# Idle-time matmuls on the tensor engine inside the edge aggregation loop, with their constant operand and PSUM placement

A Trainium2 kernel in raw Bass, reviewed for correctness before it was run.

## The reference

~~~python
import numpy as np
import jax
import jax.numpy as jnp
def _softmax(x, axis=-1):
    return jax.nn.softmax(x, axis=axis)
def _gelu(x):
    return jax.nn.gelu(x, approximate=True)
def _silu(x):
    return jax.nn.silu(x)
def _sigmoid(x):
    return jax.nn.sigmoid(x)
def _layernorm(x, axis=-1, eps=1e-05):
    m = jnp.mean(x, axis=axis, keepdims=True)
    v = jnp.var(x, axis=axis, keepdims=True)
    return (x - m) / jnp.sqrt(v + eps)
def _scatter_add(tgt, idx, src, axis=0):
    return tgt.at[idx].add(src)
def _segment_sum(src, seg, n):
    return jax.ops.segment_sum(src, seg, n)
kernel_name = 'mk_gnn_resnorm_d4_gnn_r16_e3bad9'
def setup_inputs(seed: int=0):
    np.random.seed(seed)
    _w = jnp.asarray
    def _rec_inputs():
        import jax
        import jax.numpy as jnp
        _gk = jax.random.key(seed)
        x = -0.0002117 + 1 * jax.random.normal(jax.random.fold_in(_gk, 1), (3125, 256), jnp.float32)
        src = jax.random.randint(jax.random.fold_in(_gk, 2), (100000,), 0, 3125, jnp.int32)
        dst = jax.random.randint(jax.random.fold_in(_gk, 3), (100000,), 0, 3125, jnp.int32)
        _o = jnp.argsort(dst, stable=True)
        src = src[_o]
        dst = dst[_o]
        edge_type_8 = jax.random.randint(jax.random.fold_in(_gk, 13), (100000,), 0, 8, jnp.int32)
        edge_weight = jax.random.uniform(jax.random.fold_in(_gk, 14), (100000,), jnp.float32, 0.0, 0.999998)
        edge_weight_n2 = jax.random.uniform(jax.random.fold_in(_gk, 15), (100000,), jnp.float32, 0.0, 0.999998)
        return (x, src, dst, edge_type_8, edge_weight, edge_weight_n2)
    x, src, dst, edge_type_8, edge_weight, edge_weight_n2 = _rec_inputs()
    def _L0_gnn_setup():
        import jax, jax.numpy as jnp
        import numpy as np
        N_NODES = 6250
        N_EDGES = 50000
        DIM = 256
        EPS = 1e-05
        key = jax.random.key(seed)
        ks = jax.random.split(key, 12)
        H = DIM
        s = 1.0 / np.sqrt(H)
        s2 = 1.0 / np.sqrt(2 * H)
        return {'feat': jax.random.normal(ks[0], (N_NODES, DIM), dtype=jnp.float32), 'src': jax.random.randint(ks[1], (N_EDGES,), 0, N_NODES, dtype=jnp.int32), 'dst': jax.random.randint(ks[2], (N_EDGES,), 0, N_NODES, dtype=jnp.int32), 'iw': jax.random.uniform(ks[3], (N_EDGES,), dtype=jnp.float32), 'ow': jax.random.uniform(ks[4], (N_EDGES,), dtype=jnp.float32), 'gamma': jnp.ones((DIM,), jnp.float32), 'beta': jnp.zeros((DIM,), jnp.float32), 'W_in': jax.random.uniform(ks[5], (H, H), jnp.float32, -s, s), 'b_in': jax.random.uniform(ks[6], (H,), jnp.float32, -s, s), 'W_out': jax.random.uniform(ks[7], (H, H), jnp.float32, -s, s), 'b_out': jax.random.uniform(ks[8], (H,), jnp.float32, -s, s), 'W_x2i': jax.random.uniform(ks[9], (2 * H, 2 * H), jnp.float32, -s2, s2), 'b_x2i': jax.random.uniform(ks[10], (2 * H,), jnp.float32, -s2, s2), 'W_h2h': jax.random.uniform(ks[11], (H, 2 * H), jnp.float32, -s, s)}
    _L0_gnn_all = _L0_gnn_setup()
    _L0_gnn_in = {k: v for k, v in _L0_gnn_all.items() if k in ('gamma', 'beta', 'W_in', 'b_in', 'W_out', 'b_out', 'W_x2i', 'b_x2i', 'W_h2h')}
    del _L0_gnn_all
    def _L1_gnn_setup():
        import jax, jax.numpy as jnp
        import numpy as np
        N_NODES = 1250
        N_EDGES = 20000
        IN_DIM = 256
        OUT_DIM = 256
        NUM_RELS = 8
        NUM_BASES = 4
        key = jax.random.key(seed)
        k = jax.random.split(key, 7)
        return {'h': jax.random.normal(k[0], (N_NODES, IN_DIM), dtype=jnp.float32), 'basis': jax.random.normal(k[1], (NUM_BASES, IN_DIM, OUT_DIM), dtype=jnp.float32) * (6.0 / (IN_DIM + OUT_DIM)) ** 0.5, 'w_comp': jax.random.normal(k[2], (NUM_RELS, NUM_BASES), dtype=jnp.float32), 'bias': jax.random.normal(k[3], (OUT_DIM,), dtype=jnp.float32) * 0.01, 'src': jax.random.randint(k[4], (N_EDGES,), 0, N_NODES, dtype=jnp.int32), 'dst': jax.random.randint(k[5], (N_EDGES,), 0, N_NODES, dtype=jnp.int32), 'etype': jax.random.randint(k[6], (N_EDGES,), 0, NUM_RELS, dtype=jnp.int32)}
    _L1_gnn_all = _L1_gnn_setup()
    _L1_gnn_in = {k: v for k, v in _L1_gnn_all.items() if k in ('basis', 'w_comp', 'bias')}
    del _L1_gnn_all
    def _L2_gnn_setup():
        import jax, jax.numpy as jnp
        import numpy as np
        C = 1.0
        SQC = 1.0
        MIN_NORM = 1e-15
        PROJ_EPS = 0.004
        def _norm(x):
            return jnp.clip(jnp.linalg.norm(x, axis=-1, keepdims=True), MIN_NORM)
        def logmap0(x):
            n = _norm(x)
            return jnp.arctanh(jnp.minimum(SQC * n, 1.0 - 1e-07)) * x / (SQC * n)
        def expmap0(u):
            n = _norm(u)
            return jnp.tanh(SQC * n) * u / (SQC * n)
        def proj(x):
            n = _norm(x)
            maxn = (1.0 - PROJ_EPS) / SQC
            return jnp.where(n > maxn, x / n * maxn, x)
        def mobius_add(x, y):
            x2 = jnp.sum(x * x, -1, keepdims=True)
            y2 = jnp.sum(y * y, -1, keepdims=True)
            xy = jnp.sum(x * y, -1, keepdims=True)
            num = (1.0 + 2.0 * C * xy + C * y2) * x + (1.0 - C * x2) * y
            den = 1.0 + 2.0 * C * xy + C * C * x2 * y2
            return num / jnp.clip(den, MIN_NORM)
        N, E, DIN, H, DH = (3125, 50000, 256, 4, 64)
        key = jax.random.key(seed)
        k1, k2, k3, k4, k5, k6, k7 = jax.random.split(key, 7)
        x = proj(0.01 * jax.random.normal(k1, (N, DIN), jnp.float32))
        src = jax.random.randint(k2, (E,), 0, N)
        off = jax.random.randint(k3, (E,), 1, N)
        dst = (src + off) % N
        edge_index = jnp.stack([src, dst]).astype(jnp.int64)
        glorot = float(np.sqrt(2.0 / (DIN + H * DH)))
        W = glorot * jax.random.normal(k4, (H * DH, DIN), jnp.float32)
        b_lin = 0.01 * jax.random.normal(k5, (H * DH,), jnp.float32)
        ga = float(np.sqrt(6.0 / (1 + 2 * DH)))
        att = jax.random.uniform(k6, (H, 2 * DH), jnp.float32, -ga, ga)
        b_conv = jnp.zeros((H * DH,), jnp.float32)
        return {'x': x, 'edge_index': edge_index, 'W': W, 'b_lin': b_lin, 'att': att, 'b_conv': b_conv}
    _L2_gnn_all = _L2_gnn_setup()
    _L2_gnn_in = {k: v for k, v in _L2_gnn_all.items() if k in ('W', 'b_lin', 'att', 'b_conv')}
    del _L2_gnn_all
    def _L3_gnn_setup():
        import jax, jax.numpy as jnp
        import numpy as np
        N_NODES = 3125
        N_EDGES = 50000
        D_IN = 256
        D_OUT = 256
        N_REL = 8
        key = jax.random.key(seed)
        k_x, k_ei, k_et, k_w = jax.random.split(key, 4)
        x = jax.random.normal(k_x, (N_NODES, D_IN), dtype=jnp.float32)
        edge_index = jax.random.randint(k_ei, (2, N_EDGES), 0, N_NODES, dtype=jnp.int32)
        edge_type = jax.random.randint(k_et, (N_EDGES,), 0, N_REL, dtype=jnp.int32)
        limit = float(np.sqrt(6.0 / (D_IN + D_OUT)))
        weight = jax.random.uniform(k_w, (N_REL, D_IN, D_OUT), dtype=jnp.float32, minval=-limit, maxval=limit)
        bias = jnp.zeros((D_OUT,), dtype=jnp.float32)
        return {'x': x, 'edge_index': edge_index, 'edge_type': edge_type, 'weight': weight, 'bias': bias}
    _L3_gnn_all = _L3_gnn_setup()
    _L3_gnn_in = {k: v for k, v in _L3_gnn_all.items() if k in ('weight', 'bias')}
    del _L3_gnn_all
    return {'x': x, 'src': src, 'dst': dst, 'edge_type_8': edge_type_8, 'edge_weight': edge_weight, 'edge_weight_n2': edge_weight_n2, 'L0_gnn_gamma': _L0_gnn_in['gamma'], 'L0_gnn_beta': _L0_gnn_in['beta'], 'L0_gnn_W_in': _L0_gnn_in['W_in'], 'L0_gnn_b_in': _L0_gnn_in['b_in'], 'L0_gnn_W_out': _L0_gnn_in['W_out'], 'L0_gnn_b_out': _L0_gnn_in['b_out'], 'L0_gnn_W_x2i': _L0_gnn_in['W_x2i'], 'L0_gnn_b_x2i': _L0_gnn_in['b_x2i'], 'L0_gnn_W_h2h': _L0_gnn_in['W_h2h'], 'L1_gnn_basis': _L1_gnn_in['basis'], 'L1_gnn_w_comp': _L1_gnn_in['w_comp'], 'L1_gnn_bias': _L1_gnn_in['bias'], 'L2_gnn_W': _L2_gnn_in['W'], 'L2_gnn_b_lin': _L2_gnn_in['b_lin'], 'L2_gnn_att': _L2_gnn_in['att'], 'L2_gnn_b_conv': _L2_gnn_in['b_conv'], 'L3_gnn_weight': _L3_gnn_in['weight'], 'L3_gnn_bias': _L3_gnn_in['bias']}
def reference(x, src, dst, edge_type_8, edge_weight, edge_weight_n2, L0_gnn_gamma, L0_gnn_beta, L0_gnn_W_in, L0_gnn_b_in, L0_gnn_W_out, L0_gnn_b_out, L0_gnn_W_x2i, L0_gnn_b_x2i, L0_gnn_W_h2h, L1_gnn_basis, L1_gnn_w_comp, L1_gnn_bias, L2_gnn_W, L2_gnn_b_lin, L2_gnn_att, L2_gnn_b_conv, L3_gnn_weight, L3_gnn_bias):
    import jax
    import jax.numpy as jnp
    def _L0_gnn_ref(feat, src, dst, iw, ow, gamma, beta, W_in, b_in, W_out, b_out, W_x2i, b_x2i, W_h2h):
        import jax, jax.numpy as jnp
        import numpy as np
        N_NODES = 6250
        N_EDGES = 50000
        DIM = 256
        EPS = 1e-05
        N = feat.shape[0]
        num_steps = 1
        mean = jnp.mean(feat, axis=0)
        var = jnp.var(feat, axis=0)
        h = (feat - mean) * jax.lax.rsqrt(var + EPS) * gamma + beta
        for _ in range(num_steps):
            feat_in = h @ W_in + b_in
            feat_out = h @ W_out + b_out
            a_in = jax.ops.segment_sum(feat_in[src] * iw[:, None], dst, num_segments=N)
            a_out = jax.ops.segment_sum(feat_out[dst] * ow[:, None], src, num_segments=N)
            a = jnp.concatenate((a_in, a_out), axis=1)
            xi = a @ W_x2i + b_x2i
            hh = h @ W_h2h
            i_i, i_n = jnp.split(xi, 2, axis=1)
            h_i, h_n = jnp.split(hh, 2, axis=1)
            input_gate = jax.nn.sigmoid(i_i + h_i)
            new_gate = jnp.tanh(i_n + h_n)
            h = new_gate + input_gate * (h - new_gate)
        return h
    def _L1_gnn_ref(h, basis, w_comp, bias, src, dst, etype):
        import jax, jax.numpy as jnp
        import numpy as np
        N_NODES = 1250
        N_EDGES = 20000
        IN_DIM = 256
        OUT_DIM = 256
        NUM_RELS = 8
        NUM_BASES = 4
        in_dim, out_dim = (h.shape[1], basis.shape[2])
        num_rels = w_comp.shape[0]
        wr = basis.reshape(in_dim, NUM_BASES, out_dim)
        weight = jnp.einsum('rb,ibo->iro', w_comp, wr)
        weight = weight.reshape(num_rels, in_dim, out_dim)
        t = jnp.einsum('nd,rdo->rno', h, weight)
        msg = t[etype, src]
        agg = jax.ops.segment_sum(msg, dst, num_segments=h.shape[0])
        return jax.nn.relu(agg + bias)
    def _L2_gnn_ref(x, edge_index, W, b_lin, att, b_conv):
        import jax, jax.numpy as jnp
        import numpy as np
        C = 1.0
        SQC = 1.0
        MIN_NORM = 1e-15
        PROJ_EPS = 0.004
        def _norm(x):
            return jnp.clip(jnp.linalg.norm(x, axis=-1, keepdims=True), MIN_NORM)
        def logmap0(x):
            n = _norm(x)
            return jnp.arctanh(jnp.minimum(SQC * n, 1.0 - 1e-07)) * x / (SQC * n)
        def expmap0(u):
            n = _norm(u)
            return jnp.tanh(SQC * n) * u / (SQC * n)
        def proj(x):
            n = _norm(x)
            maxn = (1.0 - PROJ_EPS) / SQC
            return jnp.where(n > maxn, x / n * maxn, x)
        def mobius_add(x, y):
            x2 = jnp.sum(x * x, -1, keepdims=True)
            y2 = jnp.sum(y * y, -1, keepdims=True)
            xy = jnp.sum(x * y, -1, keepdims=True)
            num = (1.0 + 2.0 * C * xy + C * y2) * x + (1.0 - C * x2) * y
            den = 1.0 + 2.0 * C * xy + C * C * x2 * y2
            return num / jnp.clip(den, MIN_NORM)
        N, E, DIN, H, DH = (3125, 50000, 256, 4, 64)
        n = x.shape[0]
        xh = proj(expmap0(logmap0(x) @ W.T))
        hb = proj(expmap0(b_lin[None, :]))
        xh = proj(mobius_add(xh, hb))
        loop = jnp.arange(n)
        src = jnp.concatenate([edge_index[0], loop])
        dst = jnp.concatenate([edge_index[1], loop])
        logx = logmap0(xh).reshape(H, n, DH)
        s_i = jnp.einsum('hnd,hd->nh', logx, att[:, :DH])
        s_j = jnp.einsum('hnd,hd->nh', logx, att[:, DH:])
        alpha = jax.nn.leaky_relu(s_i[dst] + s_j[src], 0.2)
        m = jax.ops.segment_max(alpha, dst, num_segments=n)
        a = jnp.exp(alpha - m[dst])
        ssum = jax.ops.segment_sum(a, dst, num_segments=n)
        a = a / jnp.clip(ssum[dst], MIN_NORM)
        xj = jnp.take(logx, src, axis=1).transpose(1, 0, 2)
        out = jax.ops.segment_sum(xj * a[:, :, None], dst, num_segments=n)
        out = out.transpose(1, 0, 2).reshape(n, H * DH) + b_conv
        out = jax.nn.relu(out)
        return proj(expmap0(out))
    def _L3_gnn_ref(x, edge_index, edge_type, weight, bias):
        import jax, jax.numpy as jnp
        import numpy as np
        N_NODES = 3125
        N_EDGES = 50000
        D_IN = 256
        D_OUT = 256
        N_REL = 8
        num_nodes = x.shape[0]
        row, col = (edge_index[0], edge_index[1])
        xt = jnp.einsum('ni,rio->rno', x, weight)
        messages = xt[edge_type, col]
        out = jax.ops.segment_sum(messages, row, num_segments=num_nodes)
        return jax.nn.relu(out + bias)
    edge_index = jnp.stack([src, dst])
    x = _layernorm(x + _L0_gnn_ref(x, src, dst, edge_weight, edge_weight_n2, L0_gnn_gamma, L0_gnn_beta, L0_gnn_W_in, L0_gnn_b_in, L0_gnn_W_out, L0_gnn_b_out, L0_gnn_W_x2i, L0_gnn_b_x2i, L0_gnn_W_h2h), axis=-1)
    x = _layernorm(x + _L1_gnn_ref(x, L1_gnn_basis, L1_gnn_w_comp, L1_gnn_bias, src, dst, edge_type_8), axis=-1)
    x = _layernorm(x + _L2_gnn_ref(x, edge_index, L2_gnn_W, L2_gnn_b_lin, L2_gnn_att, L2_gnn_b_conv), axis=-1)
    x = _layernorm(x + _L3_gnn_ref(x, edge_index, edge_type_8, L3_gnn_weight, L3_gnn_bias), axis=-1)
    return x
_drawn_inputs = setup_inputs
def setup_inputs(seed=0):
    import zlib
    import numpy as np
    out = dict(_drawn_inputs(seed))
    spreads = {'L0_gnn_gamma': (1.0, 0.2),
     'L0_gnn_beta': (0.0, 0.1),
     'L2_gnn_b_conv': (0.0, 0.1),
     'L3_gnn_bias': (0.0, 0.435)}
    factors = {'L1_gnn_bias': 55.709, 'L2_gnn_b_lin': 64.0, 'L2_gnn_att': 8.0}
    for name, (base, spread) in spreads.items():
        noise = np.random.default_rng([zlib.crc32(name.encode()), seed]).standard_normal(out[name].shape)
        drawn = base * np.exp(spread * noise) if base else spread * noise
        out[name] = jnp.asarray(drawn.astype(out[name].dtype))
    for name, factor in factors.items():
        out[name] = (out[name] * factor).astype(out[name].dtype)
    return out
~~~

## The kernel before

This version passed the check below.

Parts that the change does not touch are left out, as marked.

~~~python
from contextlib import ExitStack
import numpy as np
import concourse.bass as bass
from concourse import mybir
F32 = mybir.dt.float32
BF16 = mybir.dt.bfloat16
I32 = mybir.dt.int32
I16 = mybir.dt.int16
ALU = mybir.AluOpType
ACT = mybir.ActivationFunctionType
AX = mybir.AxisListType
P = 128
N = 3125
E = 100000
D = 256
R = 8
NB = 4
H = 4
DH = D // H
T = -(-N // P)
NP = T * P
LAST = N - (T - 1) * P
BUCKETS = T + 1
B32 = 32
GRP = 4
RING = 4
BODY = GRP * RING
EC = -(-E // (P * BODY)) * BODY
EH = EC // 2
PAIRS = -(-E // (2 * P)) + T
CH = -(-2 * PAIRS // BODY) * BODY
CHP = -(-(P * EC + BUCKETS * (2 * P - 1)) // (2 * P)) * 2 + GRP
LOOPS = CH // BODY
EPS = 1e-5
MAXN = 1.0 - 0.004
LARGEST = float(np.float32(1.0 - 1e-7))
STEP = 2.0 ** 100
class Count:
    def __init__(self, eng, sem):
        self.eng, self.sem, self.n, self.base, self.k = eng, sem, 0, None, 0
    def step(self, ins):
        ins.then_inc(self.sem, 1)
        if self.base is None:
            self.n += 1
        else:
            self.k += 1
    def value(self):
        return self.n if self.base is None else self.base + self.k
    def wait(self, but=0):
        self.eng.wait_ge(self.sem, self.value() - but)
    def enter(self, i, per):
        assert self.base is None or self.k == self.per, (self.k, self.per)
        self.base, self.k, self.per = i * per + self.n, 0, per
    def leave(self, count):
        assert self.k == self.per, (self.k, self.per)
        self.n, self.base = self.n + count * self.per, None
class Mem:
    def __init__(self, nc, ctx, tag):
        self.nc, self.ctx, self.tag, self.sems = nc, ctx, tag, []
        ctx.callback(self.clear)
    def clear(self):
        if self.sems:
            self.nc.clear_and_free_semaphores(self.sems)
            self.nc.all_engine_barrier()
    def sb(self, name, shape, dt=F32):
        return self.ctx.enter_context(self.nc.sbuf_tensor(f"{self.tag}_{name}", shape, dt))
    def ps(self, name, shape, dt=F32):
        return self.ctx.enter_context(self.nc.psum_tensor(f"{self.tag}_{name}", shape, dt))
    def sem(self, name):
        self.sems.append(self.nc.alloc_semaphore(f"{self.tag}_{name}"))
        return self.sems[-1]
class Shared:
    pass
def make_constants(nc, g):
    with ExitStack() as ctx:
        m = Mem(nc, ctx, "const")
        made = m.sem("made")
        nums = m.sb("nums", [P, CHP], I32)
        pair_nums = m.sb("pair_nums", [P, CHP // 2], I32)
        block = ctx.enter_context(nc.Block())
        @block.gpsimd
        def _(pool):
            nc.gpsimd.iota(nums[:], [[1, CHP]], base=0, channel_multiplier=0).then_inc(made, 1)
            nc.gpsimd.iota(pair_nums[:], [[2 * P, CHP // 2]], base=0, channel_multiplier=0).then_inc(made, 1)
            nc.gpsimd.memset(g.ident[:], 0.0).then_inc(made, 1)
            nc.gpsimd.memset(g.earlier[:], 1.0).then_inc(made, 1)
            nc.gpsimd.memset(g.ones_b[:], 1.0)
            nc.gpsimd.memset(g.ones_f[:], 1.0)
            pool.wait_ge(made, 4)
            nc.gpsimd.tensor_copy(g.iota[:], nums[:])
            nc.gpsimd.tensor_copy(g.pair_start[:], pair_nums[:])
            nc.gpsimd.tensor_copy(g.iota_b[:], nums[:, 0:P])
            nc.gpsimd.affine_select(out=g.ident[:], in_=g.ident[:], compare_op=ALU.not_equal, fill=1.0,
                                    base=0, pattern=[[-1, P]], channel_multiplier=1).then_inc(made, 1)
            pool.wait_ge(made, 5)
            nc.gpsimd.tensor_copy(g.ident_b[:], g.ident[:])
            nc.gpsimd.affine_select(out=g.earlier[:], in_=g.earlier[:], compare_op=ALU.is_gt, fill=0.0,
                                    base=0, pattern=[[1, P]], channel_multiplier=-1)
def sort_edges(nc, g, a, h_dram):
    src, dst, etype, w_in, w_out = (a[n] for n in ("src", "dst", "edge_type_8", "edge_weight", "edge_weight_n2"))
    rec_dram = [nc.dram_tensor(f"records_by_{k}", (P * CHP, 4), F32) for k in ("dst", "src")]
    with ExitStack() as ctx:
        m = Mem(nc, ctx, "sort")
        e_end = [m.sb("e_dst", [P, EC], I32), m.sb("e_src", [P, EC], I32)]
        e_type = m.sb("e_type", [P, EC], I32)
        e_w = [m.sb("e_w_in", [P, EC]), m.sb("e_w_out", [P, EC])]
        empty = g.tmp.rearrange("p t d -> p (t d)")[:, 0:CHP * 4].rearrange("p (c w) -> p c w", w=4)
        records = [g.acc[:].rearrange("p t d -> p (t d)")[:, k * EC * 4:(k + 1) * EC * 4]
                   .rearrange("p (c w) -> p c w", w=4) for k in range(2)]
        place = [m.sb(f"place_{k}", [P, EC], I32) for k in range(2)]
        early = g.rec[1][:].rearrange("p c w -> p (c w)")
        tile_no, local = early[:, 0:EC].bitcast(I32), early[:, EC:2 * EC].bitcast(I32)
        running, rest_of = early[0:B32, 2 * EC:3 * EC], early[0:B32, 3 * EC:4 * EC]
        tile_b = m.sb("tile_b", [P, EC], BF16)
        in_h = (T * D * 2) // EC
        hots_h = g.big[:, 0:T * D].bitcast(BF16)[:, 0:in_h * EC].rearrange("p (b c) -> p b c", c=EC)
        hots_own = m.sb("hots", [P, BUCKETS - in_h, EC], BF16)
        hot_of = [hots_h[:, b, :] if b < in_h else hots_own[:, b - in_h, :] for b in range(BUCKETS)]
        row_of = m.sb("row_of", [P, 2 * B32 - 1], BF16)
        pick = m.sb("pick", [3 * B32, BUCKETS, P], BF16)
        below = m.sb("below", [B32, B32])
        zeros = m.sb("zeros", [B32, EH])
        middle = m.sb("middle", [B32, EC], BF16)
        parts = m.sb("parts", [3 * B32, EC], BF16)
        sizes = m.sb("sizes", [B32, 3])
        sizes_i = m.sb("sizes_i", [B32, 2], I32)
        passed = m.sb("passed", [B32, CHP // 2], BF16)
        spare = g.tmp.rearrange("p t d -> p (t d)")[:, CHP * 4:CHP * 4 + 3 * EC]
        rank, pos = spare[:, 0:EC], spare[:, EC:2 * EC]
        pos_i = spare[:, 2 * EC:3 * EC].bitcast(I32)
        ring_rec = m.sb("ring_rec", [P, BODY, 4])
        ring_place = m.sb("ring_place", [P, BODY], I32)
        ranks = m.ps("ranks", [P, 2, 2, 512])
        total = m.ps("total", [P, 2, 512])
        filled = m.sem("filled")
        edges_in = m.sem("edges_in")
        emptied = m.sem("emptied")
        hot_ready = m.sem("hot_ready")
        totaled = m.sem("totaled")
        sized = m.sem("sized")
        based = m.sem("based")
        split = m.sem("split")
        tiled = m.sem("tiled")
        ranked = m.sem("ranked")
        picked = m.sem("picked")
        masks = m.sem("masks")
        vec_step = m.sem("vec_step")
        placed = m.sem("placed")
        staged = m.sem("staged")
        tick = m.sem("tick")
        landed = [m.sem(f"landed_{r}") for r in range(RING)]
        rec_in = m.sem("rec_in")
        gamma, beta, mean, rstd, var, tmp = (m.sb(n, [P, D]) for n in ("gamma", "beta", "mean", "rstd", "var", "tmp"))
        ones_last = m.sb("ones_last", [P, P])
        p_mean = m.ps("p_mean", [P, 2, 512])
        x_in, masked, summed, squared, h_ready, h_out = (m.sem(n) for n in (
            "x_in", "masked", "summed", "squared", "h_ready", "h_out"))
        roots = Roots(nc, m)
        block = ctx.enter_context(nc.Block())
        full = P - 1
        rest = E - full * EC
        steps = EC // BODY
        @block.sync
        def _(sp):
# ... lines 165 to 289 left out
        def _(pe):
            pe.wait_ge(masks, 8)
            for k in range(2):
# ... lines 293 to 299 left out
                nc.tensor.matmul(ranks[0:B32, 0, 0, 0:1], below[:], sizes[:, 0:1],
                                 start=True, stop=True).then_inc(based, 1)
                pe.wait_ge(split, k + 1)
                nc.tensor.matmul(ranks[:, 1, 1, 0:CHP // 2], g.ones_b[0:B32, :], passed[:],
                                 start=True, stop=True).then_inc(tiled, 1)
                for b in range(BUCKETS):
                    pe.wait_ge(picked, (BUCKETS + 1) * k + b)
                    for h in range(2):
                        cols = slice(h * EH, (h + 1) * EH)
                        nc.tensor.matmul(ranks[:, b % 2, h, 0:EH], g.earlier[:], hot_of[b][:, cols],
                                         start=True, stop=False)
                        last = nc.tensor.matmul(ranks[:, b % 2, h, 0:EH], pick[:, b, :], parts[:, cols],
                                                start=False, stop=True)
                    last.then_inc(ranked, 1)
            pe.wait_ge(x_in, 64)
# ... lines 315 to 324 left out
        def _(act):
# ... lines 326 to 329 left out
            for k in range(2):
# ... lines 331 to 337 left out
                with act.Fori(1, steps) as i:
                    for r in range(RING):
                        act.wait_ge(landed[r], i * (16 * GRP) + 16 * GRP * steps * k)
                        stage(k, i * BODY + r * GRP, r)
        @block.gpsimd
        def _(pool):
            nc.gpsimd.memset(row_of[:], 0.0).then_inc(masks, 1)
            nc.gpsimd.memset(pick[:], 0.0).then_inc(masks, 1)
            nc.gpsimd.memset(below[:], 1.0).then_inc(masks, 1)
            pool.wait_ge(masks, 3)
            nc.gpsimd.memset(row_of[:, B32 - 1:B32], 1.0).then_inc(masks, 1)
            for n in range(3):
                pool.wait_ge(masks, 4 + n)
                nc.gpsimd.affine_select(out=pick[n * B32:(n + 1) * B32, :, :], in_=pick[n * B32:(n + 1) * B32, :, :],
                                        compare_op=ALU.not_equal, fill=1.0, base=0,
                                        pattern=[[1, BUCKETS], [0, P]], channel_multiplier=-1).then_inc(masks, 1)
            pool.wait_ge(masks, 7)
            nc.gpsimd.affine_select(out=below[:], in_=below[:], compare_op=ALU.is_gt, fill=0.0,
                                    base=0, pattern=[[1, B32]], channel_multiplier=-1).then_inc(masks, 1)
            nc.gpsimd.memset(ones_last[:], 1.0).then_inc(masked, 1)
            pool.wait_ge(masked, 1)
            nc.gpsimd.affine_select(out=ones_last[:], in_=ones_last[:], compare_op=ALU.is_gt, fill=0.0,
                                    base=LAST, pattern=[[0, P]], channel_multiplier=-1).then_inc(masked, 1)
            pool.wait_ge(emptied, 32)
            for k in range(2):
                with pool.Fori(0, steps) as i:
                    for r in range(RING):
                        pool.wait_ge(staged, i * RING + (r + 1 + RING * steps * k))
                        pool.sem_inc(tick, 1)
                        for j in range(r * GRP, (r + 1) * GRP):
                            pool.indirect_dma_start(rec_dram[k].ap(), bass.IndirectOffsetOnAxis(
                                ap=ring_place[:, j:j + 1], axis=0), ring_rec[:, j, :], None).then_inc(landed[r], 16)
def aggregate(nc, g, tag, k, table, words, word, acc, weighted, ones_column):
    width = words + ones_column
    with ExitStack() as ctx:
        m = Mem(nc, ctx, tag)
        rows = m.sb("rows", [P, BODY, width])
        hot = m.sb("hot", [P, BODY, P])
        ring_row = m.sb("ring_row", [P, BODY], I32)
        ring_end = m.sb("ring_end", [P, BODY, 2])
        sums = m.ps("sums", [P, 2 * RING, 512])
        ready = m.sem("ready")
        staged = m.sem("staged")
        tick = m.sem("tick")
        hot_ready = m.sem("hot_ready")
        summed = m.sem("summed")
        psum_free = m.sem("psum_free")
        added = m.sem("added")
        landed = [m.sem(f"landed_{r}") for r in range(RING)]
        block = ctx.enter_context(nc.Block())
        @block.scalar
        def _(act):
            def stage(at, r):
                s = slice(r * GRP, (r + 1) * GRP)
                nc.scalar.copy(ring_row[:, s], g.rec[k][:, bass.ds(at, GRP), word])
                nc.scalar.copy(ring_end[:, s, :], g.rec[k][:, bass.ds(at, GRP), 2:4]).then_inc(staged, 1)
            for r in range(RING):
                stage(r * GRP, r)
            with act.Fori(1, LOOPS) as i:
                for r in range(RING):
                    act.wait_ge(summed, i * RING + (r + 1 - RING))
                    stage(i * BODY + r * GRP, r)
        @block.gpsimd
        def _(pool):
            if ones_column:
                nc.gpsimd.memset(rows[:, :, words:width], 1.0).then_inc(ready, 1)
            with pool.Fori(0, LOOPS) as i:
                for r in range(RING):
                    pool.wait_ge(staged, i * RING + (r + 1))
                    pool.sem_inc(tick, 1)
                    for j in range(r * GRP, (r + 1) * GRP):
                        pool.indirect_dma_start(rows[:, j, 0:words], None, table, bass.IndirectOffsetOnAxis(
                            ap=ring_row[:, j:j + 1], axis=0)).then_inc(landed[r], 16)
        @block.tensor
        def _(pe):
            if ones_column:
                pe.wait_ge(ready, 1)
            with pe.Fori(0, LOOPS) as i:
                for r in range(RING):
                    pe.wait_ge(landed[r], i * (16 * GRP) + 16 * GRP)
                    pe.wait_ge(hot_ready, i * RING + (r + 1))
                    pe.wait_ge(psum_free, i * RING + (r + 1))
                    for q in range(GRP):
                        j = r * GRP + q
                        last = nc.tensor.matmul(sums[:, 2 * r + q // 2, 0:width], hot[:, j, :], rows[:, j, :],
                                                start=q % 2 == 0, stop=q % 2 == 1)
                    last.then_inc(summed, 1)
        @block.vector
        def _(dve):
            def build(i, r):
                dve.wait_ge(staged, i * RING + (r + 1))
                s = slice(r % RING * GRP, (r % RING + 1) * GRP)
                if weighted:
                    for j in range(s.start, s.stop):
                        last = nc.vector.tensor_scalar(hot[:, j, :], g.iota[:, 0:P], ring_end[:, j, 0:1],
                                                       ring_end[:, j, 1:2], ALU.is_equal, ALU.mult)
                else:
                    last = nc.vector.tensor_tensor(
                        hot[:, s, :], g.iota[:, 0:P].unsqueeze(1).broadcast_to([P, GRP, P]),
                        ring_end[:, s, 0].unsqueeze(2).broadcast_to([P, GRP, P]), ALU.is_equal)
                last.then_inc(hot_ready, 1)
            def turn_of(i, last_turn):
                tiles = tiles_of(nc, mybir.EngineType.DVE, g.pair_tile[k], i * (BODY // 2), BODY // 2)
                for r in range(RING):
                    if not (last_turn and r >= RING - 2):
                        build(i, r + 2)
                    dve.wait_ge(summed, i * RING + (r + 1))
                    for q in range(2):
                        if not (isinstance(i, int) and i + r + q == 0):
                            dve.wait_ge(added, i * (2 * RING) + (2 * r + q))
                        at = acc[:, bass.ds(tiles[2 * r + q], 1), 0:width].rearrange("p t d -> p (t d)")
                        nc.vector.tensor_tensor(at, sums[:, 2 * r + q, 0:width], at, ALU.add).then_inc(added, 1)
                    dve.wait_ge(added, i * (2 * RING) + (2 * r + 2))
                    dve.sem_inc(psum_free, 1)
            dve.sem_inc(psum_free, RING)
            build(0, 0)
            build(0, 1)
            turn_of(0, False)
            with dve.Fori(1, LOOPS - 1) as i:
                turn_of(i, False)
            turn_of(LOOPS - 1, True)
class Vector:
    def __init__(self, nc, dve, count, roots=None):
        self.nc, self.dve, self.c, self.roots, self.asked = nc, dve, count, roots, 0
    def did(self, ins):
        self.c.step(ins)
        self.c.wait()
    def ts(self, out, x, s0, op0, s1=None, op1=ALU.bypass):
        self.did(self.nc.vector.tensor_scalar(out, x, s0, s1, op0, op1))
    def tt(self, out, x, y, op):
        self.did(self.nc.vector.tensor_tensor(out, x, y, op))
    def stt(self, out, x, s, y, op0, op1):
        self.did(self.nc.vector.scalar_tensor_tensor(out, x, s, y, op0, op1))
    def recip(self, out, x):
        self.did(self.nc.vector.reciprocal(out, x))
    def row_sum(self, out, x):
        self.did(self.nc.vector.tensor_reduce(out, x, AX.X, ALU.add))
    def sqrt(self, out, x, tmp):
        self.asked += 1
        self.dve.sem_inc(self.roots.asked, 1)
        self.dve.wait_ge(self.roots.given, self.asked)
        self.ts(out, out, 1e-30, ALU.max)
        self.recip(tmp, out)
        self.tt(tmp, tmp, x, ALU.mult)
        self.tt(out, out, tmp, ALU.add)
        self.ts(out, out, 0.5, ALU.mult)
    def to_one(self, scale, norm, most, tmp):
        self.recip(tmp, norm)
        self.ts(tmp, tmp, most, ALU.mult, 1.0, ALU.min)
        self.tt(scale, scale, tmp, ALU.mult)
class Roots:
    def __init__(self, nc, m):
        self.nc, self.asked, self.given, self.k = nc, m.sem("root_asked"), m.sem("root_given"), 0
    def root(self, act, out, x):
        self.k += 1
        act.wait_ge(self.asked, self.k)
        self.nc.scalar.activation(out, x, ACT.Sqrt).then_inc(self.given, 1)
# ... lines 495 to 538 left out
def gated_update(nc, g, a):
    with ExitStack() as ctx:
# ... lines 541 to 575 left out
        def _(pe):
# ... lines 577 to 585 left out
            for s in range(4):
                nc.tensor.matmul(p_g[0:3, 0, :], b_cols[:, s, :], w_x[:, s, :], start=s == 0, stop=False)
            nc.tensor.matmul(p_g[0:3, 0, :], unit[:], b_x[:], start=False, stop=True).then_inc(product, 1)
            pe.wait_ge(copied, 5)
            def transposes(t, b):
# ... lines 591 to 594 left out
            def products(t, b):
                pe.wait_ge(back, t * 3 + 3)
                pe.wait_ge(acted, t + 1)
                for s in range(6):
                    nc.tensor.matmul(p_g[:, b, :], turned[:, b, s, :], w_all[:, s, :], start=s == 0, stop=False)
                nc.tensor.matmul(p_g[:, b, :], side_t[:, b, :], b_all[:], start=False, stop=True).then_inc(gates, 1)
            def step(t, b):
                transposes(t + 1, 1 - b)
# ... lines 603 to 678 left out
def relation_tables(nc, g, a, tag, t_dram, relational):
    parts = 2 if relational else 1
    with ExitStack() as ctx:
# ... lines 682 to 698 left out
        def _(sp):
# ... lines 700 to 718 left out
            sp.wait_ge(stored[1], 16 * (T // 2))
        @block.gpsimd
        def _(pool):
            if not relational:
                pool.wait_ge(loaded, loads)
                for s in range(2):
                    nc.gpsimd.tensor_copy(mix[:, s, :].rearrange("p (j b) -> p j b", b=NB),
                                          comp[:].unsqueeze(1).broadcast_to([P, P // NB, NB])).then_inc(made, 1)
                pool.wait_ge(made, 2)
                for s in range(2):
                    v = mix[:, s, :].rearrange("p (j b) -> p j b", b=NB)
                    nc.gpsimd.affine_select(out=v, in_=v, compare_op=ALU.is_ge, fill=0.0, base=P * s,
                                            pattern=[[-R, P // NB], [0, NB]], channel_multiplier=1).then_inc(made, 1)
                pool.wait_ge(made, 4)
                for s in range(2):
                    v = mix[:, s, :].rearrange("p (j b) -> p j b", b=NB)
                    nc.gpsimd.affine_select(out=v, in_=v, compare_op=ALU.is_ge, fill=0.0, base=R - 1 - P * s,
                                            pattern=[[R, P // NB], [0, NB]], channel_multiplier=-1).then_inc(made, 1)
        @block.tensor
# ... lines 738 to 778 left out
        def _(dve):
# ... lines 780 to 795 left out
            for q in range(2):
                tile_work(q, q, None, True)
            with dve.Fori(1, T // 2) as i:
                for q in range(2):
                    tile_work(i * 2 + q, q, i * 16, True)
            tile_work(T - 1, 0, 16 * (T // 2), False)
def relu_update(nc, g, tag, bias_ap, after=None, out=None):
# ... lines 803 to 831 left out
def hyperbolic_prepare(nc, g, a, lx_dram, msg_dram, sj_dram):
    with ExitStack() as ctx:
# ... lines 834 to 906 left out
        def _(dve):
# ... lines 908 to 939 left out
            S = {n: t[:] for n, t in s.items()}
# ... lines 941 to 1009 left out
def neighbour_max(nc, g, sj_dram):
    PER = GRP * 2
    with ExitStack() as ctx:
# ... lines 1013 to 1029 left out
        def _(act):
# ... lines 1031 to 1049 left out
            with act.Fori(0, T) as t:
                act.wait_ge(turn, t + 1)
                nc.scalar.copy(four[:].rearrange("p h n -> p (h n)"),
                               low[:, bass.ds(t, 1), :, :].rearrange("p t h n -> p (t h n)")).then_inc(copied, 1)
        @block.gpsimd
        def _(pool):
            with pool.Fori(0, LOOPS) as i:
# ... lines 1057 to 1123 left out
def attend(nc, g, msg_dram):
    W = D + H
    PARTS = 3 * 2 * H
    with ExitStack() as ctx:
# ... lines 1128 to 1136 left out
        ring_row = m.sb("ring_row", [P, BODY], I32)
        sums = m.ps("sums", [P, 4, 512])
        p_t = m.ps("p_t", [P, 2, 2 * GRP, P], BF16)
        p_s = m.ps("p_s", [P, 2, 512])
        (staged, tick, hot_ready, widened, turn, back, looked, alphas, exps, ready, summed, added, vec, psum_free) = (
            m.sem(n) for n in ("staged", "tick", "hot_ready", "widened", "turn", "back", "looked", "alphas", "exps", "ready",
                               "summed", "added", "vec", "psum_free"))
        landed = [m.sem(f"landed_{r}") for r in range(RING)]
        block = ctx.enter_context(nc.Block())
        @block.gpsimd
        def _(pool):
            with pool.Fori(0, LOOPS) as i:
# ... lines 1149 to 1155 left out
        def _(act):
# ... lines 1157 to 1180 left out
            widen(0, 0)
            turn_of(0, first=True)
            with act.Fori(1, LOOPS - 1) as i:
                turn_of(i)
            turn_of(LOOPS - 1, last=True)
        @block.tensor
        def _(pe):
            def turn_over(i, r):
                pe.wait_ge(hot_ready, i * RING + (r + 1))
                for q in range(GRP):
                    last = nc.tensor.transpose(p_t[:, r % 2, q, :], hot_b[:, (r % RING) * GRP + q, :], g.ident_b[:])
                last.then_inc(turn, 1)
            def look(i, r, tiles):
                pe.wait_ge(back, i * RING + (r + 1))
                for q in range(GRP):
                    last = nc.tensor.matmul(p_s[:, r % 2, PARTS * q:PARTS * (q + 1)], hot_t[:, r % 2, q, :],
                                            g.sm3[:, bass.ds(tiles[q // 2], 1), :].rearrange("p t s -> p (t s)"),
                                            start=True, stop=True)
                last.then_inc(looked, 1)
            def turn_of(i, last_turn=False):
                tiles = tiles_of(nc, mybir.EngineType.PE, g.pair_tile[0], i * (BODY // 2) + 2, BODY // 2)
                for r in range(RING):
# ... lines 1203 to 1208 left out
                    pe.wait_ge(ready, n)
                    pe.wait_ge(psum_free, n)
                    for q in range(GRP):
                        last = nc.tensor.matmul(sums[:, 2 * (r % 2) + q // 2, 0:W], hot[:, r * GRP + q, :],
                                                weighted[:, r * GRP + q, :], start=q % 2 == 0, stop=q % 2 == 1)
                    last.then_inc(summed, 1)
# ... lines 1215 to 1217 left out
            with pe.Fori(0, LOOPS - 1) as i:
                turn_of(i)
            turn_of(LOOPS - 1, True)
        @block.vector
        def _(dve):
# ... lines 1223 to 1233 left out
            def add(i, r, tiles):
                dve.wait_ge(summed, i * RING + (r + 1))
                for q in range(2):
                    if not (isinstance(i, int) and i + r + q == 0):
                        dve.wait_ge(added, i * (2 * RING) + (2 * r + q))
                    at = g.acc[:, bass.ds(tiles[q], 1), 0:W].rearrange("p t d -> p (t d)")
                    nc.vector.tensor_tensor(at, sums[:, 2 * (r % 2) + q, 0:W], at, ALU.add).then_inc(added, 1)
                dve.wait_ge(added, i * (2 * RING) + (2 * r + 2))
                dve.sem_inc(psum_free, 1)
            def scores(i, r, one_hot=None):
                n, al = i * RING + (r + 1), alpha[:, r % 2, :, :]
# ... lines 1245 to 1260 left out
            def turn_of(i, first=False, last_turn=False):
# ... lines 1262 to 1267 left out
                for r in range(RING):
# ... lines 1269 to 1278 left out
                    if not (first and r == 0):
                        before = tiles[2 * r:2 * r + 2]
                        add(i, r - 1, before) if r else add(i - 1, RING - 1, before)
            dve.sem_inc(psum_free, 2)
            build(0, 0)
            build(0, 1)
            build(0, 2)
            scores(0, 0)
            turn_of(0, first=True)
            with dve.Fori(1, LOOPS - 1) as i:
                turn_of(i)
            c.leave(LOOPS - 1)
            turn_of(LOOPS - 1, last_turn=True)
            add(LOOPS - 1, RING - 1, tiles_of(nc, mybir.EngineType.DVE, g.pair_tile[0],
                                              LOOPS * (BODY // 2) - 2, 2))
def hyperbolic_finish(nc, g, a, msg_dram, o_dram):
    W = D + H
# ... lines 1296 to 1306 left out
        y, tmp = g.y, g.tmp
        flat = o_dram.ap().rearrange("n (q d) -> (n q) d", d=DH)
        @block.sync
        def _(sp):
            sp.dma_start(bias[:], row_of_all(a["L2_gnn_b_conv"])).then_inc(loaded, 16)
            sp.dma_start(y, msg_dram.ap()[:, 0:D].rearrange("(t p) d -> p t d", p=P)).then_inc(loaded, 16)
            sp.wait_ge(divided, 1)
            for h in range(H):
                sp.dma_start(flat[h * N:h * N + (T - 1) * P, :].rearrange("(t p) d -> p t d", p=P),
                             y[:, 0:T - 1, h * DH:(h + 1) * DH]).then_inc(out_stored, 16)
                sp.dma_start(flat[h * N + (T - 1) * P:(h + 1) * N, :],
                             y[0:LAST, T - 1, h * DH:(h + 1) * DH]).then_inc(out_stored, 16)
            sp.wait_ge(out_stored, 128)
            sp.dma_start(y[:, 0:T - 1, :], o_dram.ap()[0:(T - 1) * P, :].rearrange("(t p) d -> p t d", p=P)
                         ).then_inc(out_in, 16)
            sp.dma_start(y[0:LAST, T - 1, :], o_dram.ap()[(T - 1) * P:N, :]).then_inc(out_in, 16)
        @block.scalar
        def _(act):
            act.wait_ge(alphas, 1)
            nc.scalar.activation(own[:], own[:], ACT.Exp).then_inc(exps, 1)
            roots.root(act, norm[:], square[:])
            act.wait_ge(norms, 1)
            nc.scalar.activation(t1[:], norm[:], ACT.Tanh).then_inc(tanhs, 1)
            roots.root(act, ln.root[:], ln.var[:])
        @block.vector
        def _(dve):
            c = Count(dve, vec)
            v = Vector(nc, dve, c, roots)
            v.tt(own[:], g.si[:], g.sj[:], ALU.add)
            v.ts(tmp_h[:], own[:], 0.2, ALU.mult)
            v.tt(own[:], own[:], tmp_h[:], ALU.max)
            v.tt(own[:], own[:], g.sm[:, 0:T, H:2 * H], ALU.subtract)
            dve.sem_inc(alphas, 1)
            dve.wait_ge(exps, 1)
            dve.wait_ge(loaded, 32)
            v.tt(total[:], g.acc[:, 0:T, D:W], own[:], ALU.add)
            v.ts(total[:], total[:], 1e-15, ALU.max)
            v.recip(total[:], total[:])
            for h in range(H):
                cols = slice(h * DH, (h + 1) * DH)
                v.tt(y[:, :, cols], y[:, :, cols], over_features(own[:, :, h], DH), ALU.mult)
                v.tt(y[:, :, cols], y[:, :, cols], g.acc[:, 0:T, cols], ALU.add)
                v.tt(y[:, :, cols], y[:, :, cols], over_features(total[:, :, h], DH), ALU.mult)
            dve.sem_inc(divided, 1)
            dve.wait_ge(out_in, 32)
            v.tt(y, y, over_tiles(bias[:]), ALU.add)
            v.ts(y, y, 0.0, ALU.max)
            v.tt(tmp, y, y, ALU.mult)
            v.row_sum(square[:], tmp)
            v.sqrt(norm[:], square[:], t1[:])
            v.ts(norm[:], norm[:], 1e-15, ALU.max)
            dve.sem_inc(norms, 1)
            v.recip(scale[:], norm[:])
            dve.wait_ge(tanhs, 1)
            v.tt(scale[:], scale[:], t1[:], ALU.mult)
            v.tt(norm[:], norm[:], scale[:], ALU.mult)
            v.ts(norm[:], norm[:], 1e-15, ALU.max)
            v.to_one(scale[:], norm[:], MAXN, t1[:])
            v.tt(y, y, over_features(scale[:]), ALU.mult)
            v.tt(g.x[:], g.x[:], y, ALU.add)
            normalise(nc, g, ln, dve, c, v)
def build(nc, a, out):
    dram = lambda name, shape: nc.dram_tensor(name, shape, F32)
    h_dram = dram("batch_normed", (NP, D))
    t_dram = [dram(f"relation_rows_{n}", (NP * R, D)) for n in range(2)]
    lx_dram, o_dram = dram("log_rows", (NP, D)), dram("attended", (NP, D))
    msg_dram, sj_dram = dram("messages", (NP, D + H)), dram("scores", (NP, H))
    with ExitStack() as ctx:
        m = Mem(nc, ctx, "g")
        g = Shared()
        g.iota = m.sb("iota", [P, CHP])
        g.pair_start = m.sb("pair_start", [P, CHP // 2])
        g.ident = m.sb("ident", [P, P])
        g.ident_b = m.sb("ident_b", [P, P], BF16)
        g.iota_b = m.sb("iota_b", [P, P], BF16)
        g.earlier = m.sb("earlier", [P, P], BF16)
        g.ones_b = m.sb("ones_b", [P, P], BF16)
        g.ones_f = m.sb("ones_f", [P, P])
        g.rec = [m.sb(f"rec_{k}", [P, CHP, 4]) for k in range(2)]
        g.pair_tile = [m.sb(f"pair_tile_{k}", [P, CHP // 2], I32) for k in range(2)]
        make_constants(nc, g)
        g.x = m.sb("x", [P, T, D])
        g.acc = m.sb("acc", [P, T + 1, D + H])
        g.si, g.sj = m.sb("si", [P, T, H]), m.sb("sj", [P, T, H])
        g.sm = m.sb("sm", [P, T + 1, 2 * H])
        g.sm3 = m.sb("sm3", [P, T + 1, 3 * 2 * H], BF16)
        g.big = m.sb("big", [P, (T + 1) * H * P])
        g.h = g.big[:, 0:T * D].rearrange("p (t d) -> p t d", d=D)
        g.acc2 = g.big[:, T * D:T * D + (T + 1) * (D + 1)].rearrange("p (t d) -> p t d", d=D + 1)
        g.y = g.h
        g.tmp = g.big[:, T * D:2 * T * D].rearrange("p (t d) -> p t d", d=D)
        sort_edges(nc, g, a, h_dram)
        clear(nc, (g.acc[:], g.acc2))
        aggregate(nc, g, "in", 0, h_dram.ap(), D, 0, g.acc, True, 1)
        aggregate(nc, g, "out", 1, h_dram.ap(), D, 0, g.acc2, True, 1)
        gated_update(nc, g, a)
        relation_tables(nc, g, a, "mix", t_dram[0], False)
        aggregate(nc, g, "rel1", 0, t_dram[0].ap(), D, 1, g.acc, False, 0)
        relu_update(nc, g, "relu1", a["L1_gnn_bias"])
        hyperbolic_prepare(nc, g, a, lx_dram, msg_dram, sj_dram)
        neighbour_max(nc, g, sj_dram)
        clear(nc, (g.acc[:],))
        attend(nc, g, msg_dram)
        hyperbolic_finish(nc, g, a, msg_dram, o_dram)
        relation_tables(nc, g, a, "rel", t_dram[1], True)
        aggregate(nc, g, "rel3", 1, t_dram[1].ap(), D, 1, g.acc, False, 0)
        relu_update(nc, g, "relu3", a["L3_gnn_bias"], out=out)
def clear(nc, parts):
    with ExitStack() as ctx:
        block = ctx.enter_context(nc.Block())
        @block.vector
        def _(dve):
            for part in parts:
                nc.vector.memset(part, 0.0)
_TURNED = {"L0_gnn_W_in": "L0_gnn_W_in_T", "L0_gnn_W_out": "L0_gnn_W_out_T", "L2_gnn_W": "L2_gnn_W_T"}
def kernel(**inputs):
    import numpy as _np
    import concourse.bacc as _bacc
    from concourse import mybir as _mybir
    from concourse.bass_utils import run_bass_kernel_spmd as _run
    nc = _bacc.Bacc("TRN2", target_bir_lowering=False, num_devices=1)
    arrays, args = {}, {}
    for name, a in inputs.items():
        a = _np.asarray(a)
        name, a = (_TURNED[name], a.T) if name in _TURNED else (name, a)
        a = _np.ascontiguousarray(a)
        arrays[f"in_{name}"] = a
        args[name] = nc.dram_tensor(f"in_{name}", a.shape, _mybir.dt.from_np(a.dtype), kind="ExternalInput").ap()
    out = nc.dram_tensor("out_0", (N, D), F32, kind="ExternalOutput").ap()
    build(nc, args, out)
    return _run(nc, [arrays], core_ids=[0]).results[0]["out_0"]
~~~

## The change

The aggregation loop leaves the tensor engine idle while it waits for gathered rows, so its clock gate drops back to half rate. The change issues `FILL` small bf16 matmuls per group, an identity times a zero tile, as soon as the group's two PSUM banks are free and before the wait for the rows. Their results go to columns `FILL_AT:512` of those banks, which the sums never use. The real fp32 matmuls then follow at the faster clock with unchanged results.

~~~diff
--- before.py
+++ after.py
@@ -34,8 +34,10 @@
 EPS = 1e-5
 MAXN = 1.0 - 0.004
 LARGEST = float(np.float32(1.0 - 1e-7))
 STEP = 2.0 ** 100
+FILL = 16
+FILL_AT = 272
 class Count:
     def __init__(self, eng, sem):
         self.eng, self.sem, self.n, self.base, self.k = eng, sem, 0, None, 0
     def step(self, ins):
@@ -85,8 +87,9 @@
             nc.gpsimd.memset(g.ident[:], 0.0).then_inc(made, 1)
             nc.gpsimd.memset(g.earlier[:], 1.0).then_inc(made, 1)
             nc.gpsimd.memset(g.ones_b[:], 1.0)
             nc.gpsimd.memset(g.ones_f[:], 1.0)
+            nc.gpsimd.memset(g.iota_fill[:], 0.0)
             pool.wait_ge(made, 4)
             nc.gpsimd.tensor_copy(g.iota[:], nums[:])
             nc.gpsimd.tensor_copy(g.pair_start[:], pair_nums[:])
             nc.gpsimd.tensor_copy(g.iota_b[:], nums[:, 0:P])
@@ -413,11 +416,14 @@
             if ones_column:
                 pe.wait_ge(ready, 1)
             with pe.Fori(0, LOOPS) as i:
                 for r in range(RING):
+                    pe.wait_ge(psum_free, i * RING + (r + 1))
+                    for q in range(FILL):
+                        nc.tensor.matmul(sums[:, 2 * r + q % 2, FILL_AT:512], g.ident_b[:], g.iota_fill[:],
+                                         start=True, stop=True)
                     pe.wait_ge(landed[r], i * (16 * GRP) + 16 * GRP)
                     pe.wait_ge(hot_ready, i * RING + (r + 1))
-                    pe.wait_ge(psum_free, i * RING + (r + 1))
                     for q in range(GRP):
                         j = r * GRP + q
                         last = nc.tensor.matmul(sums[:, 2 * r + q // 2, 0:width], hot[:, j, :], rows[:, j, :],
                                                 start=q % 2 == 0, stop=q % 2 == 1)
@@ -1378,8 +1384,9 @@
         g.pair_start = m.sb("pair_start", [P, CHP // 2])
         g.ident = m.sb("ident", [P, P])
         g.ident_b = m.sb("ident_b", [P, P], BF16)
         g.iota_b = m.sb("iota_b", [P, P], BF16)
+        g.iota_fill = m.sb("iota_fill", [P, 512 - FILL_AT], BF16)
         g.earlier = m.sb("earlier", [P, P], BF16)
         g.ones_b = m.sb("ones_b", [P, P], BF16)
         g.ones_f = m.sb("ones_f", [P, P])
         g.rec = [m.sb(f"rec_{k}", [P, CHP, 4]) for k in range(2)]
~~~

## The check

The check is the build for the chip, then a run in the instruction-level simulator with its race detector on. The run must end, and the outputs must be finite and agree with the reference within bounds. The ways it can end:

A. it passes
B. a data race: two accesses to the same memory (SBUF, PSUM or DRAM) that nothing orders, a PSUM bank conflict among them
C. a semaphore race: a wait that different increments can meet, or an increment or clear that is not ordered with a wait and can change what the wait sees
D. deadlock or hang: instructions wait on each other for ever, whether the build finds the cycle, the simulator stops, or the run times out
E. NaN or inf turns up in an output or on the way
F. wrong values: finite, but they differ from the reference by more than the check allows
G. a read of memory that was never written or still holds another tile's data, or an access out of bounds
H. the build refuses the kernel: no space, an operand or instruction that the hardware rules do not allow, or a check of the builder such as low-precision accumulation
I. the chip stops the program with an error

## The review, before the run

**PSUM bank ownership (highest risk).** `sums` is `[P, 2 * RING, 512]`, which is all eight banks, so the fillers share banks with the real sums.
- Group (i, r) fills banks 2r and 2r+1 and then accumulates into the same two. The only other accessor is VectorE, reading `sums[:, 2 * r + q, 0:width]`.
- The change moves `pe.wait_ge(psum_free, i * RING + (r + 1))` ahead of the fillers.
- `psum_free` starts at 4 from `dve.sem_inc(psum_free, RING)` and gains one per finished group. At i=1, r=0 the wait needs 5, which is reached only after VectorE has finished group (0, 0). In general it needs group (i-1, r).
- VectorE increments only after `dve.wait_ge(added, i * (2 * RING) + (2 * r + 2))`, so both reads are complete and not merely issued.
- While VectorE reads banks 2r and 2r+1, fillers run only in banks already released. Had the wait stayed below the fillers, this would be a bank collision.

**Written bits.** The Trainium skill's PSUM page says a start matmul clears the bits of the whole 2 KiB bank, not just its own columns.
- All 16 fillers come before the real matmuls in PE program order, and each is a closed group (`start=True, stop=True`).
- The real pair begins with `start=q % 2 == 0`, which clears the bank again. No filler falls between the start matmul and its accumulating partner, so no partial sum is lost.

**Columns.** `width` is 257 or 256, and the fillers cover 272 to 511. They do not overlap, stay in one bank (bytes 1088 to 2048), and N=240 is legal. VectorE never reads past `width`.

**PE against PE.** Fillers q and q+2 overwrite the same columns with no semaphore between them. The skill's TensorE page says matmuls start and complete in program order. The old code already relied on this, with two accumulating writes per bank and one `last.then_inc(summed, 1)` covering two banks. That increment now also covers the fillers.

**Deadlock.** The three PE waits were consecutive, with no PE increment between them. Reordering them and inserting matmuls that signal nothing adds no dependency. VectorE's release of (i-1, r) needs only `summed` and `staged` values from groups PE has already issued.

**Counts.** No semaphore gains or loses an increment. `made` still reaches 4 before `pool.wait_ge(made, 4)`, because the new memset carries no increment. `summed` is still one per group.

**Operands.** `g.ident_b` is written in `make_constants` and is bf16 `[128, 128]`. `g.iota_fill` is bf16 `[128, 240]`, allocated before `make_constants(nc, g)` and fully set by `memset(g.iota_fill[:], 0.0)`. The memset has no increment, like those of `ones_b` and `ones_f`; the block boundary that publishes those publishes this one too. Identity times zero gives finite zeros.

**Space.** The new tile costs 480 bytes per partition.
- Globals come to about 146,576 bytes.
- The sort phase looks the tightest of the visible phases and adds about 58,650, for about 205,200 in all.
- The usable size is about 208 KiB (212,992), leaving more than 7 KB.
- `aggregate` itself needs under 25 KB. Some phases' allocations are hidden, but one would have to sit within 480 bytes of the limit to fail.

**Other buffers.** Reuse of `hot`, `rows`, `ring_row` and `ring_end` still hangs on `summed` and `staged`, which are unchanged. The four calls are separated by block ends and `Mem.clear`.

**Numerics.** The real products keep their operands and order, so the values should be identical.

The place that deserves the least trust is the run of unread overwrites in the filler columns. They share a bank with live sums, and only PE order separates them.

A 90%, B 4%, C 1%, D 1%, E 0.5%, F 1%, G 0.5%, H 1.5%, I 0.5%.

Forecast: A

## The result

The version passed the check. It also gave the right result on a Trainium2 chip.

## An earlier try

An earlier version of this change failed with a data race:

~~~text
PsumBankConflict: PSUM bank conflict (core 0): DVE READ(in_sums) and the earlier PE WRITE(in_sums) both use PSUM bank 0, partitions 0-31, and nothing orders them: the earlier instruction is PE instruction #385 and engine DVE is only synchronized with PE instructions through #370. Two engines may not access one 2048-byte PSUM bank within the same 32-partition quadrant at the same time, reads included and whether or not their bytes overlap (here partitions 0-127 on PE and 0-127 on DVE): the bank is one single-ported RAM per partition and the hardware does not arbitrate. On trn2 the NEFF runs to completion and NRT reports TRAINIUM_NC_ERROR_TYPE_PSUM_COLLISION (NRT_EXEC_COMPLETED_WITH_ERR, code 1004), a colliding read can return corrupted data and a colliding Activation or DVE write is mostly dropped; measured for every pairing of a PE write, an Activation read or write and a DVE read or write in one block, clean across quadrants and across banks. Order the two with a semaphore wait, or put them on different banks. (neuron-cc's scheduler fences such pairs, in a pass concourse does not run; Tile serializes the accesses to each PSUM bank.)
[cut]
~~~

From that version to this one:

~~~diff
--- before.py
+++ after.py
@@ -411,29 +411,29 @@
                     for j in range(r * GRP, (r + 1) * GRP):
                         pool.indirect_dma_start(rows[:, j, 0:words], None, table, bass.IndirectOffsetOnAxis(
                             ap=ring_row[:, j:j + 1], axis=0)).then_inc(landed[r], 16)
         @block.tensor
         def _(pe):
             if ones_column:
                 pe.wait_ge(ready, 1)
             with pe.Fori(0, LOOPS) as i:
                 for r in range(RING):
+                    pe.wait_ge(psum_free, i * RING + (r + 1))
+                    for q in range(FILL):
+                        nc.tensor.matmul(sums[:, 2 * r + q % 2, FILL_AT:512], g.ident_b[:], g.iota_fill[:],
+                                         start=True, stop=True)
                     pe.wait_ge(landed[r], i * (16 * GRP) + 16 * GRP)
                     pe.wait_ge(hot_ready, i * RING + (r + 1))
-                    pe.wait_ge(psum_free, i * RING + (r + 1))
                     for q in range(GRP):
                         j = r * GRP + q
                         last = nc.tensor.matmul(sums[:, 2 * r + q // 2, 0:width], hot[:, j, :], rows[:, j, :],
                                                 start=q % 2 == 0, stop=q % 2 == 1)
                     last.then_inc(summed, 1)
-                    for q in range(FILL):
-                        nc.tensor.matmul(sums[:, 2 * r + q % 2, FILL_AT:512], g.ident_b[:], g.iota_fill[:],
-                                         start=True, stop=True)
         @block.vector
         def _(dve):
             def build(i, r):
                 dve.wait_ge(staged, i * RING + (r + 1))
                 s = slice(r % RING * GRP, (r % RING + 1) * GRP)
                 if weighted:
                     for j in range(s.start, s.stop):
                         last = nc.vector.tensor_scalar(hot[:, j, :], g.iota[:, 0:P], ring_end[:, j, 0:1],
                                                        ring_end[:, j, 1:2], ALU.is_equal, ALU.mult)
~~~

## Which parts matter

Each of these was run through the same check:

- the change without its part at lines 89 to 89 (from `pool.wait_ge(made, 4)`) of the kernel before: read memory that it had not written, or went out of bounds ("RuntimeError: Attempt to read data for sbuf tensor g_iota_fill (id: 11) accessed memory that's uninitialized")
- the change without its part at lines 417 to 419 (from `pe.wait_ge(landed[r], i * (16 * GRP) + 16 * GRP)`) of the kernel before: passed the check

## Why

**Fillers against VectorE in the same banks.** `sums` covers all eight banks, so each filler writes a bank that VectorE reads at other times. Take group g = 4i + r, which uses banks 2r and 2r+1.

- After the fillers: they stand before the four real matmuls, and `last.then_inc(summed, 1)` follows them all. VectorE reads the group only after `dve.wait_ge(summed, i * RING + (r + 1))`, so that one increment covers the fillers too.
- Before the fillers: the previous reader of these banks is VectorE on group g-4. `pe.wait_ge(psum_free, i * RING + (r + 1))` needs g+1. VectorE starts the count at four and adds one per group after `dve.wait_ge(added, i * (2 * RING) + (2 * r + 2))`. So g+1 means that group g-4 has been fully read.

**The earlier try decides the first point.** There the fillers stood after `last.then_inc(summed, 1)`. VectorE was released by the increment while 16 more writes to the same banks were still to come.

The message fits this. VectorE is synchronised through PE #370, and the conflicting write is #385, bank 0. If #370 is the incrementing matmul and each filler is one instruction, the filler with q = 14 is #385. With r = 0 it goes to bank 2·0 + 14 % 2 = 0. The columns were disjoint (272 and up against at most 257), and that gave no protection, as the message itself says.

**How much the moved wait adds.** The diff from the earlier try both moves the fillers and moves the `psum_free` wait. The code gives a second ordering before the fillers.

- In VectorE's step for group g-3, `build(i, r + 2)` makes the one-hots of group g-1. That step follows the `added` wait of group g-4.
- PE has already waited on `hot_ready` for group g-1 before it reaches group g.

So PE at group g already knows that group g-4 has been read, even without the `psum_free` wait above the fillers. A version with that wait left below them was not run. The wait where it stands states the order directly and does not depend on how far ahead `build` runs.

**Accumulation.** Every filler has `start=True`, which clears the written bits of its whole bank. The real pair then starts with `start=q % 2 == 0`, and no filler falls between its two matmuls. A filler into the same bank between them would clear the bits, and the second product would overwrite the first instead of adding to it (not run). In the present order even overlapping columns would be overwritten by the real start matmul, so the gap at `FILL_AT` is not what keeps the values right (not run).

**The operand.** `nc.gpsimd.memset(g.iota_fill[:], 0.0)` is necessary. Without it the run stopped on a read of uninitialised `g_iota_fill`, although no output uses the filler results. The memset has no increment of its own; the end of the block in `make_constants` comes before any use in `aggregate`.

**Waits and space.** No semaphore changed its number of increments, and PE signals nothing between the three waits, so their new order adds no dependency. The build accepted the extra 480 bytes per partition.

**What is not settled.** The run without the part at lines 417 to 419 passed, but it appears to remove the whole edit of the loop and return to the old one with an unused tile. It does not test the fillers without their wait. No timing is shown, so whether the fillers keep the clock up, or delay groups whose rows have already landed, is open.

## On a chip

A simulator pass alone leaves open whether accesses it calls ordered are so on the hardware; here the version also gave the right result on a Trainium2 chip, which supports the ordering read from the code. Whether the fillers hold the array at its full clock rests on the activity windows described in the Trainium skill's page "TensorE: Matmul & The Clock Gate", and nothing shown measures it.

## The review in hindsight

The forecast was right. The deciding step was treating the bank as the unit of ownership and tracing both directions. `psum_free` at group (i, r) means that group (i-1, r) has been read, and "That increment now also covers the fillers" settles the release of VectorE. The earlier try failed exactly where that second statement is false.

One statement is a real flaw: "Had the wait stayed below the fillers, this would be a bank collision." It assumed that `psum_free` is the only order from VectorE's reads to the fillers. The code shows another. `build(i, r + 2)` for group g-1 runs after the `added` wait of group g-4, and PE waits for that build through `hot_ready` in group g-1, before any filler of group g. By that chain the banks are already free. The variant was not run, but the claim does not follow from the code.

The remark that the run of unread overwrites deserves the least trust also pointed slightly away from the risk. The sensitive place was the position of the fillers relative to `last.then_inc(summed, 1)`.

## What to carry to other kernels

When extra matmuls are added to a loop, check both sides of them for each PSUM bank they write: that something orders them after the bank's previous reader, and that they stand before the instruction whose increment releases its next reader, since work issued after that increment is not covered by it. Check also that none with a start flag falls between a start matmul and its accumulating partner in the same bank. Judge conflicts by bank and 32-partition quadrant, since disjoint columns did not save the earlier try. An operand whose product nobody uses must still be written, as the run without the memset showed. Before calling a wait indispensable, follow the other semaphores through the program order of both engines.
